# A change to a kernel

A Trainium2 kernel in Tile for eight cores. Each change is traced through the code before it is run; then its result is given, and at the end why.

## The inputs

From the reference program:

~~~python
kernel_name = 'mk_prb_d1_jaxref_r4_564115'
~~~

The reference program's inputs, by name, type and shape, before any split over the cores:

~~~text
L0_attn_x: bfloat16 [8, 1024, 256]
L0_attn_Wq: bfloat16 [256, 256]
L0_attn_bq: bfloat16 [256]
L0_attn_Wk: bfloat16 [256, 256]
L0_attn_bk: bfloat16 [256]
L0_attn_Wv: bfloat16 [256, 256]
L0_attn_bv: bfloat16 [256]
L0_attn_Wo: bfloat16 [256, 256]
L0_attn_bo: bfloat16 [256]
L0_attn_g1: bfloat16 [256]
L0_attn_b1: bfloat16 [256]
L0_attn_W1: bfloat16 [256, 1024]
L0_attn_c1: bfloat16 [1024]
L0_attn_W2: bfloat16 [1024, 256]
L0_attn_c2: bfloat16 [256]
L0_attn_g2: bfloat16 [256]
L0_attn_b2: bfloat16 [256]
L0_ffn_gate_w: bfloat16 [8, 256]
L0_ffn_expert_w: bfloat16 [8, 256, 256]
~~~

## The kernel

This version passes the check below. Parts that the changes do not touch are left out, as marked.

~~~python
import ml_dtypes
import numpy as np
from concourse import bass, mybir
from concourse.libnrt import (
    PhysicalAddress,
    get_dma_mask_from_physical,
    logical_to_physical_core_id,
)
BF = mybir.dt.bfloat16
F32 = mybir.dt.float32
I32 = mybir.dt.int32
U32 = mybir.dt.uint32
ALU = mybir.AluOpType
ACTF = mybir.ActivationFunctionType
AX = mybir.AxisListType
S, D, H, HD, FFN, E, NT = 1024, 256, 16, 16, 1024, 8, 8
WIN = 160
PAD = 64
EPS = 1e-5
RANGE = -20
PRO = (64, 0)
def input_shard_spec():
    return {"L0_attn_x": (("core_a", "core_b", "hbm"), None, None)}
def _tables(nc):
    p = np.arange(128)[:, None]
    c = np.arange(32)[None, :]
    first = np.zeros((128, 128), np.float32)
    first[0] = 1.0
    tab = np.concatenate(
        [
            np.eye(128),
            c >= p % 32,
            c <= p % 32,
            first,
            np.broadcast_to(E - np.arange(E), (128, E)),
            (p % 64) // 16 == np.arange(4)[None, :],
            p < np.arange(128)[None, :],
            np.ones((128, 128)),
            np.broadcast_to(128 * np.arange(8), (128, 8)),
            np.broadcast_to(128 * np.tril(np.ones((8, 8)), -1).reshape(-1), (128, 64)),
            np.broadcast_to(np.arange(16), (128, 16)),
        ],
        axis=1,
    )
    return nc.inline_tensor(tab.astype(ml_dtypes.bfloat16), name="tab")
def _band(nc):
    d = np.arange(640)[None, :] - 256 - np.arange(128)[:, None]
    return nc.inline_tensor(np.where(np.abs(d) <= 64, 0.0, -1e30).astype(np.float32), name="band")
def kernel(tc, ins, outs):
    nc = tc.nc
    out = outs[0]
    x = ins["L0_attn_x"]
    V, A, P, PE, SP = nc.vector, nc.scalar, nc.gpsimd, nc.tensor, nc.sync
    from contextlib import ExitStack
    es = ExitStack()
    with es:
        cp = es.enter_context(tc.sbuf_pool(name="const", bufs=1))
        wk = es.enter_context(tc.sbuf_pool(name="work", bufs=3))
        ps_s = es.enter_context(tc.psum_pool(name="ps_s", bufs=2))
        ps_m = es.enter_context(tc.psum_pool(name="ps_m", bufs=2))
        ps_av = es.enter_context(tc.psum_pool(name="ps_av", bufs=2))
        es.enter_context(tc.manual_schedule(engines={mybir.EngineType.Pool, mybir.EngineType.SP}))
        def ct(shape, dt, name):
            return cp.tile(shape, dt, name=name)
        def zero(eng, ap):
            eng.memset(ap.bitcast(F32), 0.0)
# ... lines 67 to 69 left out
        A.dma_start(out=tab[:], in_=_tables(nc)[:, :])
        for c in range(4):
            SP.dma_start(out=xt[:, 2 * c : 2 * c + 2, :], in_=xv[:, 2 * c : 2 * c + 2, :])
        def load_w(name, kt, n, eng):
            t = ct([128, kt, n], BF, name)
            eng.dma_start(out=t[:], in_=ins[name][:, :].rearrange("(k p) n -> p k n", p=128))
            return t
        ident = tab[:, 0:128]
        tri = tab[:, 128:192].rearrange("p (a c) -> p a c", a=2)
        firstrow = tab[:, 192:320]
# ... lines 80 to 86 left out
        Wq = load_w("L0_attn_Wq", 2, D, A)
        Wv = load_w("L0_attn_Wv", 2, D, SP)
        def load_pp(name, k):
            t = ct([128, k], BF, name + "_b")
            SP.dma_start(out=t[:], in_=ins[name][:].rearrange("(k p) -> p k", p=128))
            return t
        def load_bc(name):
            t = ct([128, D], BF, name + "_r")
            SP.dma_start(out=t[:], in_=ins[name][:].partition_broadcast(128))
            return t
        def load_row(name):
            t = ct([1, D], BF, name + "_r")
            SP.dma_start(out=t[:], in_=ins[name][:].unsqueeze(0))
            return t
        bqb = load_pp("L0_attn_bq", 2)
        Wo = load_w("L0_attn_Wo", 2, D, SP)
        bvb = load_pp("L0_attn_bv", 2)
        bo = load_row("L0_attn_bo")
        gw = ct([E, D], BF, "gw")
        SP.dma_start(out=gw[:], in_=ins["L0_ffn_gate_w"][:, :])
        ew = ct([128, E, 2, D], BF, "ew")
        ewv = ins["L0_ffn_expert_w"][:, :, :].rearrange("e (f p) h -> p e f h", p=128)
        for c in range(2):
            SP.dma_start(out=ew[:, 4 * c : 4 * c + 4], in_=ewv[:, 4 * c : 4 * c + 4])
        W1 = load_w("L0_attn_W1", 2, FFN, SP)
        b1b = load_pp("L0_attn_b1", 2)
        g1b = load_pp("L0_attn_g1", 2)
# ... lines 114 to 117 left out
        g2 = load_bc("L0_attn_g2")
        W2 = load_w("L0_attn_W2", 8, D, SP)
        kx = ct([128, 2, 2, 16, 4, 32], BF, "kx")
        vs = ct([128, 4, NT, 4, 17], BF, "vs")
        vbdf = [ct([128, 4352], BF, f"vbd{hf}") for hf in range(2)]
        vbd = [v[:].rearrange("p (i s t g d) -> p i s t g d", i=4, s=4, t=4, g=4) for v in vbdf]
        qT = ct([128, 2, S + 2 * PAD], BF, "qT")
        nhalf = ct([128, 8], F32, "nhalf")
        epst = ct([128, 1], F32, "epst")
# ... lines 127 to 132 left out
        es_at = ExitStack()
        atp = es_at.enter_context(tc.sbuf_pool(name="attn", bufs=1))
        NPT = 4
        PT = [atp.tile([128, 2, 4, 576], BF, name=f"PT{i}") for i in range(NPT)]
# ... lines 137 to 158 left out
        NJ = 15
        xs = nc.dram_tensor("xs", [NJ * 128, D], BF)
        ys = nc.dram_tensor("ys", [NJ * 128, D], BF)
        SP.dma_start(out=xs[:, :].rearrange("(j p) d -> p j d", p=128),
                     in_=wz[:, 0:D].unsqueeze(1).to_broadcast([128, NJ, D]))
        wps = ps_av.tile([128, 512], F32, name="av")
        for n in range(26):
            PE.matmul(wps[:], lhsT=wz[:, 0:128], rhs=wz[:], start=True, stop=True)
        mv0 = [wk.tile([128, 2, 2], F32, name=f"mv0{c}") for c in range(4)]
        sds = {}
        def ln0_stats(c):
            for j in range(2):
                st = wk.tile([128, 6], F32, name="st0")
                V.bn_stats(out=st[:], in_=xt[:, 2 * c + j, :])
                V.bn_aggr(out=mv0[c][:, j, :], in_=st[:])
            sds[c] = wk.tile([128, 2], F32, name="sd")
            A.activation(sds[c][:], mv0[c][:, :, 1], ACTF.Sqrt, bias=epst[:])
            if c == 3:
                A.activation(dummy[:, 2:4], sds[c][:], ACTF.Exp, scale=-1.0)
        def ln0_apply(c):
            V.reciprocal(out=mv0[c][:, :, 1], in_=sds[c][:])
            tp = ps_m.tile([128, 2, 256], BF, name="mm")
# ... lines 181 to 192 left out
        def proj(hf):
            cs = slice(512 * hf, 512 * hf + 512)
            for pt in range(2):
                pk = ps_s.tile([128, 2, 512], F32, name="s")
# ... lines 197 to 200 left out
                kT = wk.tile([128, 16, 32], BF, name="kT")
# ... lines 202 to 206 left out
        def vproj(t):
            pv = ps_av.tile([128, 4, 4, 16], F32, name="av")
            for k in range(2):
                PE.matmul(pv[:], lhsT=xnT[:, k, 128 * t : 128 * t + 128],
                          rhs=Wv[:, k, :].rearrange("p (g i d) -> p i g d", g=4, i=4),
                          start=k == 0, stop=k == 1)
            if t % 2:
                A.copy(vs[:, :, t, :, 0:16], pv[:])
            else:
                V.tensor_copy(vs[:, :, t, :, 0:16], pv[:])
        vdram = [nc.dram_tensor(f"vdram{hf}", [128, 1088], BF) for hf in range(2)]
        def vspread(hf):
            ts = slice(4 * hf, 4 * hf + 4)
            SP.dma_start(out=vdram[hf].rearrange("p (i t n) -> p i t n", i=4, t=4),
                         in_=vs[:, :, ts].rearrange("p i t g d -> p i t (g d)"))
            for i in range(4):
                SP.dma_start(
                    out=vbd[hf][32 * i : 32 * i + 32, i].rearrange("j s t g d -> j s (t g d)"),
                    in_=vdram[hf].rearrange("(s j) (i n) -> j i s n", s=4, i=4)[:, i])
# ... lines 226 to 230 left out
        xsb = ct([128, NJ, D], BF, "xsb")
        def gate_scores():
            gp = ps_m.tile([128, 2, E], BF, name="mm")
# ... lines 234 to 236 left out
            sc = ps_m.tile([128, NT, E], F32, name="mm")
# ... lines 238 to 241 left out
            scs = wk.tile([128, NT, E], F32, name="scs")
            V.tensor_copy(scs[:], sc[:])
            mx = wk.tile([128, NT], F32, name="mx")
            V.tensor_reduce(out=mx[:], in_=scs[:], axis=AX.X, op=ALU.max)
            eq = wk.tile([128, NT, E], F32, name="eq")
# ... lines 247 to 249 left out
            code = wk.tile([128, NT], F32, name="code")
            V.tensor_reduce(out=code[:], in_=eq[:], axis=AX.X, op=ALU.max)
            V.tensor_tensor(out=oh[:, 0:NT, :], in0=code[:].unsqueeze(2).to_broadcast([128, NT, E]), in1=eb, op=ALU.is_equal)
        def gate_sort():
            rk = ps_m.tile([128, NT + 1, E], F32, name="mm")
# ... lines 255 to 258 left out
            rks = wk.tile([128, NT + 1, E], F32, name="rks")
            V.tensor_copy(rks[:], rk[:])
            w = wk.tile([128, 16, E], F32, name="gw0")
            tl = wk.tile([128, E], F32, name="tl")
# ... lines 263 to 265 left out
            bs = wk.tile([128, E], F32, name="bs")
            V.tensor_tensor(out=w[:, 0:E, :], in0=below, in1=tl[:].unsqueeze(1).to_broadcast([128, E, E]), op=ALU.mult)
            V.tensor_reduce(out=bs[:], in_=w[:, 0:E, :], axis=AX.X, op=ALU.add)
            po = wk.tile([128, NT, E], F32, name="po")
            V.tensor_tensor(out=po[:], in0=rks[:, 0:NT, :], in1=bs[:].unsqueeze(1).to_broadcast([128, NT, E]), op=ALU.add)
            V.tensor_tensor(out=po[:], in0=po[:], in1=oh[:, 0:NT, :], op=ALU.mult)
            pos = wk.tile([128, NT], F32, name="pos")
# ... lines 273 to 282 left out
            en = wk.tile([1, E], F32, name="en")
# ... lines 284 to 287 left out
            te = wk.tile([1, 16], F32, name="te")
# ... lines 289 to 291 left out
        def load_sorted():
            for h in range(2):
                js = slice(8 * h, min(8 * h + 8, NJ))
                SP.dma_start(out=xsb[:, js, :], in_=xs[:, :].rearrange("(j p) d -> p j d", p=128)[:, js])
        weT = ct([128, E, 2, D], BF, "weT")
        xnb = ct([128, NT, D], BF, "xnb")
        base = ct([128, NT, D], BF, "base")
        c1f = ct([128, 8], F32, "c1f")
        W1g = ct([128, 2, FFN], BF, "W1g")
        dg1 = ct([128, 2, 128], BF, "dg1")
        def fold_wo():
            ro = wk.tile([128, D], BF, name="ro")
            rp = ps_m.tile([128, D], F32, name="mm")
            for k in range(2):
                PE.matmul(rp[:], lhsT=bvb[:, k : k + 1].to_broadcast([128, 128]), rhs=Wo[:, k, :],
                          start=k == 0, stop=False)
            PE.matmul(rp[:], lhsT=firstrow[0:1, :], rhs=bo[:], start=False, stop=True)
            A.copy(ro[:], rp[:])
            V.tensor_tensor(out=xnb[:], in0=xn[:], in1=ro[:].unsqueeze(1).to_broadcast([128, NT, D]), op=ALU.add)
        def fold_w1():
            c1p = ps_m.tile([128, 8], F32, name="mm")
            for f in range(8):
                for k in range(2):
                    PE.matmul(c1p[:, f : f + 1], lhsT=W1[:, k, 128 * f : 128 * f + 128], rhs=b1b[:, k : k + 1],
                              start=k == 0, stop=k == 1)
            V.tensor_tensor(out=c1f[:], in0=c1p[:], in1=c1[:], op=ALU.add)
            for k in range(2):
                V.tensor_scalar_mul(W1g[:, k, :], W1[:, k, :], g1[:, k : k + 1])
                V.tensor_scalar_mul(dg1[:, k, :], ident, g1[:, k : k + 1])
        def we_transpose(e):
            tp = ps_m.tile([128, 2, D], BF, name="mm")
            for k in range(2):
                for f in range(2):
                    PE.transpose(tp[:, k, 128 * f : 128 * f + 128], ew[:, e, f, 128 * k : 128 * k + 128], ident)
            if e % 2:
                A.copy(weT[:, e], tp[:])
            else:
                V.tensor_copy(weT[:, e], tp[:])
        def base_all():
            V.tensor_tensor(out=base[:], in0=xn[:], in1=xt[:], op=ALU.add)
            V.tensor_tensor(out=base[:], in0=base[:], in1=b2[:].unsqueeze(1).to_broadcast([128, NT, D]), op=ALU.add)
        n1T = ct([128, 2, S], BF, "n1T")
        rec = ct([128, NT, H], F32, "rec")
        obs, ots, us, mvs = {}, {}, {}, {}
        def pwin(tb, pr):
            return PT[tb % NPT][:, pr].rearrange("p g (k c) -> p g k c", c=288)[:, :, :, PRO[pr] : PRO[pr] + WIN]
        def scores(tb, pr, pt):
            v = pwin(tb, pr)
            sp = ps_s.tile([128, 2, 512], F32, name="s")
            for kk in range(2):
                kb = 4 * tb + 2 * pr + kk
                w0 = 32 * kb
                for rr in range(2):
                    PE.matmul(
                        sp[:, rr, WIN * kk : WIN * kk + WIN],
                        lhsT=kx[64 * rr : 64 * rr + 64, kb // 16, pt, kb % 16].rearrange("p i j -> p (i j)"),
                        rhs=qT[64 * rr : 64 * rr + 64, pt, w0 : w0 + WIN],
                        start=True, stop=True,
                    )
            A.activation(v[:, 2 * pt : 2 * pt + 2],
                         sp[:, :, 0 : 2 * WIN].rearrange("p r (k c) -> p r k c", c=WIN),
                         ACTF.Exp, scale=0.25)
        def mask(tb, pr):
            v = pwin(tb, pr)
            for a in range(2):
                V.tensor_tensor(
                    out=v[:, :, :, 128 * a : 128 * a + 32], in0=v[:, :, :, 128 * a : 128 * a + 32],
                    in1=tri[:, a, :].unsqueeze(1).unsqueeze(1).to_broadcast([128, 4, 2, 32]), op=ALU.mult)
        def attend(t, g, av):
            kbs = list(range(max(0, 4 * t - 2), min(31, 4 * t + 5) + 1))
            for n, kb in enumerate(kbs):
                tb, kk = kb // 4, kb % 4
                half = t - (tb - 1 if kk < 2 else tb)
                c0 = 256 * (kk % 2) + 128 * half
                PE.matmul(av[:, g], lhsT=PT[tb % NPT][:, kk // 2, g, c0 : c0 + 128],
                          rhs=vbd[kb // 16][:, :, kb % 4, kb // 4 % 4, g, :], start=n == 0, stop=n == len(kbs) - 1)
        def norm(t, av):
            avv = av[:].rearrange("p g i d -> p (g i) d")
            V.reciprocal(out=rec[:, t, :].unsqueeze(2), in_=avv[:, :, 16:17])
            obs[t] = wk.tile([128, H, HD], BF, name="ob")
            V.tensor_tensor(out=obs[t][:], in0=avv[:, :, 0:16],
                            in1=rec[:, t, :].unsqueeze(2).to_broadcast([128, H, HD]), op=ALU.mult)
        def o_transpose(t):
            tp = ps_m.tile([128, 2, 128], BF, name="mm")
            ob = obs[t][:].rearrange("p h d -> p (h d)")
            for k in range(2):
                PE.transpose(tp[:, k, :], ob[:, 128 * k : 128 * k + 128], ident)
            ots[t] = wk.tile([128, 2, 128], BF, name="OT")
            A.copy(ots[t][:], tp[:])
        def o_proj(t):
            pa = ps_m.tile([128, D], F32, name="mm")
            for k in range(2):
                PE.matmul(pa[:], lhsT=ots[t][:, k, :], rhs=Wo[:, k, :], start=k == 0, stop=k == 1)
            us[t] = wk.tile([128, D], F32, name="u")
            V.tensor_tensor(out=us[t][:], in0=pa[:], in1=xnb[:, t, :], op=ALU.add)
            st = wk.tile([128, 6], F32, name="st1")
            mvs[t] = wk.tile([128, 2], F32, name="mv1")
            V.bn_stats(out=st[:], in_=us[t][:])
            V.bn_aggr(out=mvs[t][:], in_=st[:])
            V.tensor_scalar_add(mvs[t][:, 1:2], mvs[t][:, 1:2], EPS)
            P.tensor_tensor(out=mvs[t][:, 1:2], in0=mvs[t][:, 1:2], in1=nhalf[:, 0:1], op=ALU.pow)
        n1s = {}
        def ln1(t):
            n1s[t] = wk.tile([128, D], BF, name="n1")
            V.tensor_scalar(out=n1s[t][:], in0=us[t][:], scalar1=mvs[t][:, 0:1], scalar2=mvs[t][:, 1:2],
                            op0=ALU.subtract, op1=ALU.mult)
        def n1_transpose(t):
            th = ps_m.tile([128, 2, 128], BF, name="mm")
            for k in range(2):
                PE.transpose(th[:, k, :], n1s[t][:, 128 * k : 128 * k + 128], ident)
            A.copy(n1T[:, :, 128 * t : 128 * t + 128], th[:])
        moe = ct([128, NT, D], BF, "moe")
        ysb = ct([128, NJ, D], BF, "ysb")
        xsTs = {}
        regs = []
        def load_experts():
            _, vals = nc.values_load_multi_w_load_instructions(
                tei[0:1, 0:NJ], engines=[mybir.EngineType.PE], min_val=0, max_val=E - 1,
                skip_runtime_bounds_check_because="clamped to E - 1 above, and a sum of 0/1 flags is not negative")
            regs.extend(vals)
        def job_transpose(j):
            tp = ps_m.tile([128, 2, 128], BF, name="mm")
            for k in range(2):
                PE.transpose(tp[:, k, :], xsb[:, j, 128 * k : 128 * k + 128], ident)
            xsTs[j] = wk.tile([128, 2, 128], BF, name="xsT")
            A.copy(xsTs[j][:], tp[:])
        def job_matmul(j):
            pm = ps_m.tile([128, D], F32, name="mm")
            for k in range(2):
                PE.matmul(pm[:], lhsT=xsTs[j][:, k, :], rhs=weT[:, bass.ds(regs[j], 1), k, :],
                          start=k == 0, stop=k == 1)
            V.tensor_copy(ysb[:, j, :], pm[:])
        def expert_out():
            SP.dma_start(out=ys[:, :].rearrange("(j p) d -> p j d", p=128), in_=ysb[:])
        def expert_gather(t):
            P.indirect_dma_start(
                out=moe[:, t, :], out_offset=None,
                in_=ys[:, :], in_offset=bass.IndirectOffsetOnAxis(ap=posi[:, t : t + 1], axis=0))
        ln0_stats(0)
        ln0_stats(1)
# ... lines 432 to 448 left out
        for tb in range(2):
            for pr in range(2):
                for pt in range(2):
                    scores(tb, pr, pt)
                mask(tb, pr)
                if tb == 1 and pr == 0:
                    fold_wo()
        jobs = list(range(NJ))
        pend = []
        def job_step():
            if jobs:
                j = jobs.pop(0)
                job_transpose(j)
                pend.append(j)
            if len(pend) > 1 or (pend and not jobs):
                job_matmul(pend.pop(0))
        okc = ct([128, NT], F32, "okc")
        flag = ct([1, 1], I32, "flag")
        def guard_tile(t):
            lo = wk.tile([128, H], F32, name="lo")
            V.tensor_single_scalar(lo[:], rec[:, t, :], 2.0**-RANGE, op=ALU.is_ge)
            V.scalar_tensor_tensor(out=lo[:], in0=rec[:, t, :], scalar=2.0**RANGE, in1=lo[:],
                                   op0=ALU.is_le, op1=ALU.mult)
            V.tensor_reduce(out=okc[:, t : t + 1], in_=lo[:], axis=AX.X, op=ALU.add)
        def guard_flag():
            okb = wk.tile([128, NT], BF, name="okb")
            V.tensor_copy(okb[:], okc[:])
            cnt = ps_m.tile([1, NT], F32, name="mm")
            PE.matmul(cnt[:], lhsT=ones[:, 0:1], rhs=okb[:], start=True, stop=True)
            cs = wk.tile([1, 1], F32, name="cs")
            V.tensor_reduce(out=cs[:], in_=cnt[:], axis=AX.X, op=ALU.add)
            V.tensor_copy(flag[:], cs[:])
        GT = ct([128, 4, 8, 256], BF, "GT")
        def ffn1(c):
            for f2 in range(4):
                pf = ps_s.tile([128, 2, 512], F32, name="s")
                for w in range(2):
                    f = 2 * f2 + w
                    for k in range(2):
                        PE.matmul(pf[:, w, 0:256], lhsT=W1g[:, k, 128 * f : 128 * f + 128],
                                  rhs=n1T[:, k, 256 * c : 256 * c + 256], start=k == 0, stop=k == 1)
                for w in range(2):
                    f = 2 * f2 + w
                    A.activation(GT[:, c, f, :], pf[:, w, 0:256], ACTF.Gelu_apprx_tanh, bias=c1f[:, f : f + 1])
        def safe_attention(chunks):
            with tc.sbuf_pool(name="safe", bufs=1) as sf:
                bias = sf.tile([128, 640], F32, name="bias")
                A.dma_start(out=bias[:], in_=_band(nc)[:, :])
                qc = sf.tile([128, 128], BF, name="qc")
                kc = sf.tile([128, 3, 4, 32], BF, name="kc")
                vc = sf.tile([128, 3, 2, 17], BF, name="vc")
                bc = sf.tile([128, 384], F32, name="bc")
                sc = sf.tile([128, 2, 384], F32, name="sc")
                mx = sf.tile([128, 2], F32, name="smx")
                pb = sf.tile([128, 2, 384], BF, name="pb")
                pT = sf.tile([128, 2, 384], BF, name="pT")
                rc = sf.tile([128, 2], F32, name="rc")
                ob = sf.tile([128, 4, 4, HD], BF, name="sob")
                oT = sf.tile([128, 2, 128], BF, name="soT")
                u = sf.tile([128, D], F32, name="su")
                st = sf.tile([128, 6], F32, name="sst")
                mv = sf.tile([128, 2], F32, name="smv")
                n1 = sf.tile([128, D], BF, name="sn1")
                def bound(v, hi):
                    return v.with_bounds(min_val=0, max_val=hi)
                with tc.For_i(0, NT, 1) as t:
                    T0 = bound(t - ((t + 7) >> 3) - ((t + 1) >> 3), NT - 3)
                    V.tensor_copy(bc[:], bias[:, bass.ds(bound((T0 - t) * 128 + 256, 256), 384)])
                    with tc.For_i(0, 8, 1) as n:
                        pt, i = bound(n >> 2, 1), bound(n % 4, 3)
                        V.tensor_copy(qc[:], qT[:, bass.ds(pt, 1), bass.ds(t * 128 + PAD, 128)]
                                      .rearrange("p o q -> p (o q)"))
                        for c in range(3):
                            Tc = T0 + c
                            V.tensor_copy(kc[:, c], kx[:, bass.ds(bound(Tc >> 2, 1), 1), bass.ds(pt, 1),
                                                       bass.ds(bound((Tc % 4) * 4, 12), 4), bass.ds(i, 1), :]
                                          .rearrange("p a b k i j -> p (a b k) (i j)"))
                        V.tensor_copy(vc[:], vs[:, bass.ds(i, 1), bass.ds(T0, 3), bass.ds(bound(pt * 2, 2), 2), :]
                                      .rearrange("p o t g d -> p (o t) g d"))
                        sp = ps_s.tile([128, 2, 512], F32, name="s")
                        for rr in range(2):
                            rows = slice(64 * rr, 64 * rr + 64)
                            PE.matmul(sp[:, rr, 0:384], lhsT=qc[rows], rhs=kc[rows], start=True, stop=True)
                        V.scalar_tensor_tensor(out=sc[:], in0=sp[:, :, 0:384], scalar=0.25,
                                               in1=bc[:].unsqueeze(1).to_broadcast([128, 2, 384]),
                                               op0=ALU.mult, op1=ALU.add)
                        V.tensor_reduce(out=mx[:], in_=sc[:], axis=AX.X, op=ALU.max)
                        V.tensor_tensor(out=sc[:], in0=sc[:],
                                        in1=mx[:].unsqueeze(2).to_broadcast([128, 2, 384]), op=ALU.subtract)
                        A.activation(pb[:], sc[:], ACTF.Exp)
                        tp = ps_m.tile([128, 2, 384], BF, name="mm")
                        for rr in range(2):
                            for c in range(3):
                                cs = slice(128 * c, 128 * c + 128)
                                PE.transpose(tp[:, rr, cs], pb[:, rr, cs], ident)
                        V.tensor_copy(pT[:], tp[:])
                        av = ps_av.tile([128, 2, 17], F32, name="av")
                        for rr in range(2):
                            for c in range(3):
                                PE.matmul(av[:, rr], lhsT=pT[:, rr, 128 * c : 128 * c + 128],
                                          rhs=vc[:, c, rr, :], start=c == 0, stop=c == 2)
                        V.reciprocal(out=rc[:].unsqueeze(2), in_=av[:, :, 16:17])
                        V.tensor_tensor(out=ob[:, bass.ds(bound(pt * 2, 2), 2), bass.ds(i, 1), :]
                                        .rearrange("p g o d -> p g (o d)"), in0=av[:, :, 0:16],
                                        in1=rc[:].unsqueeze(2).to_broadcast([128, 2, HD]), op=ALU.mult)
                    tp = ps_m.tile([128, 2, 128], BF, name="mm")
                    obf = ob[:].rearrange("p g i d -> p (g i d)")
                    for k in range(2):
                        PE.transpose(tp[:, k, :], obf[:, 128 * k : 128 * k + 128], ident)
                    V.tensor_copy(oT[:], tp[:])
                    pa = ps_m.tile([128, D], F32, name="mm")
                    for k in range(2):
                        PE.matmul(pa[:], lhsT=oT[:, k, :], rhs=Wo[:, k, :], start=k == 0, stop=k == 1)
                    V.tensor_tensor(out=u[:], in0=pa[:], in1=xnb[:, bass.ds(t, 1), :].rearrange("p o d -> p (o d)"), op=ALU.add)
                    V.bn_stats(out=st[:], in_=u[:])
                    V.bn_aggr(out=mv[:], in_=st[:])
                    V.tensor_scalar_add(mv[:, 1:2], mv[:, 1:2], EPS)
                    P.tensor_tensor(out=mv[:, 1:2], in0=mv[:, 1:2], in1=nhalf[:, 0:1], op=ALU.pow)
                    V.tensor_scalar(out=n1[:], in0=u[:], scalar1=mv[:, 0:1], scalar2=mv[:, 1:2],
                                    op0=ALU.subtract, op1=ALU.mult)
                    th = ps_m.tile([128, 2, 128], BF, name="mm")
                    for k in range(2):
                        PE.transpose(th[:, k, :], n1[:, 128 * k : 128 * k + 128], ident)
                    V.tensor_copy(n1T[:, :, bass.ds(t * 128, 128)], th[:])
                if chunks:
                    n1c = sf.tile([128, 2, 256], BF, name="n1c")
                    w1c = sf.tile([128, 2, 128], BF, name="w1c")
                    b1c = sf.tile([128, 1], F32, name="b1c")
                    with tc.For_i(0, 8 * chunks, 1) as n:
                        c, f = bound(n >> 3, chunks - 1), bound(n % 8, 7)
                        V.tensor_copy(n1c[:], n1T[:, :, bass.ds(bound(c * 256, 256 * chunks - 256), 256)])
                        V.tensor_copy(w1c[:], W1g[:, :, bass.ds(bound(f * 128, 896), 128)])
                        V.tensor_copy(b1c[:], c1f[:, bass.ds(f, 1)])
                        pf = ps_m.tile([128, 256], F32, name="mm")
                        for k in range(2):
                            PE.matmul(pf[:], lhsT=w1c[:, k, :], rhs=n1c[:, k], start=k == 0, stop=k == 1)
                        A.activation(GT[:, bass.ds(c, 1), bass.ds(f, 1), :].rearrange("p a b n -> p (a b n)"), pf[:],
                                     ACTF.Gelu_apprx_tanh, bias=b1c[:])
        for t in range(NT + 2):
            if t < NT:
                av = ps_av.tile([128, 4, 4, 17], F32, name="av")
            if t == 3:
                load_experts()
            for h in range(2):
                if t + 2 < NT:
                    scores(t + 2, h, 0)
                    scores(t + 2, h, 1)
                if h == 0 and 1 <= t <= NT:
                    o_transpose(t - 1)
                if t < NT:
                    attend(t, 2 * h, av)
                if h == 0 and 1 <= t <= NT:
                    o_proj(t - 1)
                if h == 1 and 2 <= t:
                    ln1(t - 2)
                if t < 4:
                    we_transpose(2 * t + h)
                if t == 4 and h == 0:
                    fold_w1()
                if t == 5 and h == 0:
                    base_all()
                if t + 2 < NT:
                    mask(t + 2, h)
                if t >= 3:
                    job_step()
                if t < NT:
                    attend(t, 2 * h + 1, av)
                if t >= 3:
                    job_step()
            if 2 <= t:
                n1_transpose(t - 2)
            if t >= 7:
                ffn1(t - 7)
            if t < NT:
                norm(t, av)
                guard_tile(t)
                if t == NT - 1:
                    guard_flag()
        while jobs or pend:
            job_step()
        expert_out()
        es_at.close()
        good = nc.values_load(flag[0:1, 0:1], min_val=0, max_val=S * H,
                              skip_runtime_bounds_check_because="a sum of S * H flags that are 0 or 1")
        with tc.If(good < S * H):
            safe_attention(3)
        fin = ct([128, NT, D], BF, "fin")
        recv = nc.dram_tensor("recv", [128, 8, NT, D], BF)
        def rest_of(t):
            V.tensor_tensor(out=base[:, t, :], in0=base[:, t, :], in1=moe[:, t, :], op=ALU.add)
        parts = [[0, 1], [2, 3], [4, 5], [6], [7]]
        mv2, p2s = {}, {}
        def ffn2_mm(c):
            tiles = parts[c]
            n = len(tiles)
            mv2[c] = mv = wk.tile([128, 2, 2], F32, name="mv2")
            p2s[c] = []
            for j, t in enumerate(tiles):
                p2 = (ps_av if c % 2 else ps_m).tile([128, D], F32, name="av" if c % 2 else "mm")
                p2s[c].append(p2)
                PE.matmul(p2[:], lhsT=firstrow[0:1, :], rhs=cb1[:], start=True, stop=False)
                for k in range(2):
                    PE.matmul(p2[:, 128 * k : 128 * k + 128], lhsT=n1T[:, k, 128 * t : 128 * t + 128],
                              rhs=dg1[:, k, :], start=False, stop=False)
                for f in range(8):
                    PE.matmul(p2[:], lhsT=GT[:, t // 2, f, 128 * (t % 2) : 128 * (t % 2) + 128], rhs=W2[:, f, :],
                              start=False, stop=f == 7)
                st = wk.tile([128, 6], F32, name="st2")
                V.bn_stats(out=st[:], in_=p2[:])
                V.bn_aggr(out=mv[:, j, :], in_=st[:])
            V.tensor_scalar_add(mv[:, 0:n, 1], mv[:, 0:n, 1], EPS)
        def ffn2_pow(c):
            n = len(parts[c])
            P.tensor_tensor(out=mv2[c][:, 0:n, 1], in0=mv2[c][:, 0:n, 1], in1=nhalf[:, 0:n], op=ALU.pow)
        def ffn2_fin(c):
            tiles, mv = parts[c], mv2[c]
            n = len(tiles)
            for t in tiles:
                rest_of(t)
            for j, t in enumerate(tiles):
                n2 = wk.tile([128, D], BF, name="n2")
                if j:
                    nm = wk.tile([128, 1], F32, name="nm")
                    V.scalar_tensor_tensor(out=nm[:], in0=mv[:, j, 0:1], scalar=-1.0, in1=mv[:, j, 1:2],
                                           op0=ALU.mult, op1=ALU.mult)
                    A.activation(n2[:], p2s[c][j][:], ACTF.Identity, scale=mv[:, j, 1:2], bias=nm[:])
                else:
                    V.tensor_scalar(out=n2[:], in0=p2s[c][j][:], scalar1=mv[:, j, 0:1], scalar2=mv[:, j, 1:2],
                                    op0=ALU.subtract, op1=ALU.mult)
                V.tensor_tensor(out=n2[:], in0=n2[:], in1=g2[:], op=ALU.mult)
                V.tensor_tensor(out=fin[:, t, :], in0=n2[:], in1=base[:, t, :], op=ALU.add)
            SP.dma_start(out=out[0].rearrange("(t p) d -> p t d", p=128)[:, tiles[0] : tiles[0] + n],
                         in_=fin[:, tiles[0] : tiles[0] + n])
        def gather(cc, c):
            tiles = parts[c]
            ts = slice(tiles[0], tiles[-1] + 1)
            for arm in tc.SwitchCoreId([mybir.EngineType.Pool, mybir.EngineType.SP], n=256):
                node = arm.logical // 128
                r = arm.logical % 8
                lead = arm.logical % 128 - r
                dst = logical_to_physical_core_id(lead, node, trn_type="TRN2")
                if r == 0:
                    total = 0
                    for q in range(1, 8):
                        src = logical_to_physical_core_id(lead + q, node, trn_type="TRN2")
                        total += bin(get_dma_mask_from_physical(src, dst)).count("1")
                    cc.wait_inc(cc.sems[c], total, acquire=[recv[:, :, ts]])
                    for t in tiles:
                        SP.dma_start(
                            out=out[1:8].rearrange("q (t p) d -> p t q d", p=128)[:, t],
                            in_=recv[:, 1:8, t])
                else:
                    pa = PhysicalAddress.from_phys(dst)
                    mask = get_dma_mask_from_physical(arm.pa.phys, dst)
                    cc.remote_dma(
                        recv[:, r, ts], fin[:, ts],
                        remote_sem=cc.sems[c], pid=pa.pnc, routing_id=pa.rid, dma_engine_mask=mask)
        with tc.collective(replica_groups=[list(range(8))], shared_outs=[recv[:]], sems=len(parts)) as cc:
            cc.wait_entry_barrier(synchronizes=[recv[:]])
            for t in range(4):
                expert_gather(t)
            ffn2_mm(0)
            ffn2_pow(0)
            for t in range(4, 8):
                expert_gather(t)
            ffn2_mm(1)
            ffn2_pow(1)
            ffn2_fin(0)
            gather(cc, 0)
            ffn1(3)
            ffn2_mm(2)
            ffn2_pow(2)
            ffn2_fin(1)
            gather(cc, 1)
            ffn2_mm(3)
            ffn2_mm(4)
            ffn2_pow(3)
            ffn2_fin(2)
            gather(cc, 2)
            ffn2_fin(3)
            ffn2_pow(4)
            gather(cc, 3)
            ffn2_fin(4)
            gather(cc, 4)
~~~

## The check

Each version is built for the chip and then run in the instruction-level simulator with its race detector on. The run must end, and the outputs must be finite and agree with the reference within bounds. A version can fail by a data race, a semaphore race, a deadlock, NaN or inf, wrong values, a read of memory that it has not written, or a refusal by the build. The simulator fills memory that was never written with NaN and refuses most reads of bytes that still belong to an earlier tile. Tile gives a tile its slot at its first write; tiles of one tag take their slots in the order in which the code first writes them, while other ready work may be reordered; a deadlock over slots is found when the kernel is built.

## Change 1, to the kernel above

~~~diff
--- before.py
+++ after.py
@@ -45,7 +45,7 @@
     return nc.inline_tensor(tab.astype(ml_dtypes.bfloat16), name="tab")
 def _band(nc):
     d = np.arange(640)[None, :] - 256 - np.arange(128)[:, None]
-    return nc.inline_tensor(np.where(np.abs(d) <= 64, 0.0, -1e30).astype(np.float32), name="band")
+    return nc.inline_tensor(np.where(np.abs(d) <= 64, 0.0, -1e30).astype(ml_dtypes.bfloat16), name="band")
 def kernel(tc, ins, outs):
     nc = tc.nc
     out = outs[0]
@@ -409,20 +409,25 @@
                 tei[0:1, 0:NJ], engines=[mybir.EngineType.PE], min_val=0, max_val=E - 1,
                 skip_runtime_bounds_check_because="clamped to E - 1 above, and a sum of 0/1 flags is not negative")
             regs.extend(vals)
-        def job_transpose(j):
-            tp = ps_m.tile([128, 2, 128], BF, name="mm")
-            for k in range(2):
-                PE.transpose(tp[:, k, :], xsb[:, j, 128 * k : 128 * k + 128], ident)
-            xsTs[j] = wk.tile([128, 2, 128], BF, name="xsT")
-            A.copy(xsTs[j][:], tp[:])
-        def job_matmul(j):
-            pm = ps_m.tile([128, D], F32, name="mm")
-            for k in range(2):
-                PE.matmul(pm[:], lhsT=xsTs[j][:, k, :], rhs=weT[:, bass.ds(regs[j], 1), k, :],
-                          start=k == 0, stop=k == 1)
-            V.tensor_copy(ysb[:, j, :], pm[:])
-        def expert_out():
-            SP.dma_start(out=ys[:, :].rearrange("(j p) d -> p j d", p=128), in_=ysb[:])
+        def job_transpose(p):
+            n = min(2, NJ - 2 * p)
+            tp = ps_m.tile([128, 2, 2, 128], BF, name="mm")
+            for q in range(n):
+                for k in range(2):
+                    PE.transpose(tp[:, q, k, :], xsb[:, 2 * p + q, 128 * k : 128 * k + 128], ident)
+            xsTs[p] = wk.tile([128, 2, 2, 128], BF, name="xsT")
+            A.copy(xsTs[p][:, 0:n], tp[:, 0:n])
+        def job_matmul(p):
+            n = min(2, NJ - 2 * p)
+            pm = ps_m.tile([128, 2, D], F32, name="mm")
+            for q in range(n):
+                for k in range(2):
+                    PE.matmul(pm[:, q], lhsT=xsTs[p][:, q, k, :], rhs=weT[:, bass.ds(regs[2 * p + q], 1), k, :],
+                              start=k == 0, stop=k == 1)
+            V.tensor_copy(ysb[:, 2 * p : 2 * p + n, :], pm[:, 0:n])
+            if p in (3, 7):
+                js = slice(8 * (p // 4), 2 * p + n)
+                SP.dma_start(out=ys[:, :].rearrange("(j p) d -> p j d", p=128)[:, js], in_=ysb[:, js])
         def expert_gather(t):
             P.indirect_dma_start(
                 out=moe[:, t, :], out_offset=None,
@@ -453,7 +458,7 @@
                 mask(tb, pr)
                 if tb == 1 and pr == 0:
                     fold_wo()
-        jobs = list(range(NJ))
+        jobs = list(range(8))
         pend = []
         def job_step():
             if jobs:
@@ -478,6 +483,7 @@
             cs = wk.tile([1, 1], F32, name="cs")
             V.tensor_reduce(out=cs[:], in_=cnt[:], axis=AX.X, op=ALU.add)
             V.tensor_copy(flag[:], cs[:])
+        band = _band(nc)
         GT = ct([128, 4, 8, 256], BF, "GT")
         def ffn1(c):
             for f2 in range(4):
@@ -492,31 +498,35 @@
                     A.activation(GT[:, c, f, :], pf[:, w, 0:256], ACTF.Gelu_apprx_tanh, bias=c1f[:, f : f + 1])
         def safe_attention(chunks):
             with tc.sbuf_pool(name="safe", bufs=1) as sf:
-                bias = sf.tile([128, 640], F32, name="bias")
-                A.dma_start(out=bias[:], in_=_band(nc)[:, :])
-                qc = sf.tile([128, 128], BF, name="qc")
-                kc = sf.tile([128, 3, 4, 32], BF, name="kc")
+                ef = ew[:].rearrange("p e f h -> p (e f h)")
+                bc = ef[:, 0:768].bitcast(F32)
+                u = ef[:, 768:1280].bitcast(F32)
+                kc = ef[:, 1280:1664].rearrange("p (c b j) -> p c b j", c=3, b=4)
+                qc = ef[:, 1664:1792]
+                ob = ef[:, 1792:2048].rearrange("p (g i d) -> p g i d", g=4, i=4)
+                oT = ef[:, 2048:2304].rearrange("p (k q) -> p k q", k=2)
+                n1 = ef[:, 2304:2560]
+                n1c = ef[:, 2560:3072].rearrange("p (k q) -> p k q", k=2)
+                w1c = ef[:, 3072:3328].rearrange("p (k q) -> p k q", k=2)
+                xf = xsb[:].rearrange("p j d -> p (j d)")
+                sc = xf[:, 0:1536].bitcast(F32).rearrange("p (r n) -> p r n", r=2)
+                pb = xf[:, 1536:2304].rearrange("p (r n) -> p r n", r=2)
+                pT = xf[:, 2304:3072].rearrange("p (r n) -> p r n", r=2)
+                bias = xf[:, 3072:3712]
+                A.dma_start(out=bias, in_=band[:, :])
                 vc = sf.tile([128, 3, 2, 17], BF, name="vc")
-                bc = sf.tile([128, 384], F32, name="bc")
-                sc = sf.tile([128, 2, 384], F32, name="sc")
                 mx = sf.tile([128, 2], F32, name="smx")
-                pb = sf.tile([128, 2, 384], BF, name="pb")
-                pT = sf.tile([128, 2, 384], BF, name="pT")
                 rc = sf.tile([128, 2], F32, name="rc")
-                ob = sf.tile([128, 4, 4, HD], BF, name="sob")
-                oT = sf.tile([128, 2, 128], BF, name="soT")
-                u = sf.tile([128, D], F32, name="su")
                 st = sf.tile([128, 6], F32, name="sst")
                 mv = sf.tile([128, 2], F32, name="smv")
-                n1 = sf.tile([128, D], BF, name="sn1")
                 def bound(v, hi):
                     return v.with_bounds(min_val=0, max_val=hi)
                 with tc.For_i(0, NT, 1) as t:
                     T0 = bound(t - ((t + 7) >> 3) - ((t + 1) >> 3), NT - 3)
-                    V.tensor_copy(bc[:], bias[:, bass.ds(bound((T0 - t) * 128 + 256, 256), 384)])
+                    V.tensor_copy(bc, bias[:, bass.ds(bound((T0 - t) * 128 + 256, 256), 384)])
                     with tc.For_i(0, 8, 1) as n:
                         pt, i = bound(n >> 2, 1), bound(n % 4, 3)
-                        V.tensor_copy(qc[:], qT[:, bass.ds(pt, 1), bass.ds(t * 128 + PAD, 128)]
+                        V.tensor_copy(qc, qT[:, bass.ds(pt, 1), bass.ds(t * 128 + PAD, 128)]
                                       .rearrange("p o q -> p (o q)"))
                         for c in range(3):
                             Tc = T0 + c
@@ -529,19 +539,19 @@
                         for rr in range(2):
                             rows = slice(64 * rr, 64 * rr + 64)
                             PE.matmul(sp[:, rr, 0:384], lhsT=qc[rows], rhs=kc[rows], start=True, stop=True)
-                        V.scalar_tensor_tensor(out=sc[:], in0=sp[:, :, 0:384], scalar=0.25,
-                                               in1=bc[:].unsqueeze(1).to_broadcast([128, 2, 384]),
+                        V.scalar_tensor_tensor(out=sc, in0=sp[:, :, 0:384], scalar=0.25,
+                                               in1=bc.unsqueeze(1).to_broadcast([128, 2, 384]),
                                                op0=ALU.mult, op1=ALU.add)
-                        V.tensor_reduce(out=mx[:], in_=sc[:], axis=AX.X, op=ALU.max)
-                        V.tensor_tensor(out=sc[:], in0=sc[:],
+                        V.tensor_reduce(out=mx[:], in_=sc, axis=AX.X, op=ALU.max)
+                        V.tensor_tensor(out=sc, in0=sc,
                                         in1=mx[:].unsqueeze(2).to_broadcast([128, 2, 384]), op=ALU.subtract)
-                        A.activation(pb[:], sc[:], ACTF.Exp)
+                        A.activation(pb, sc, ACTF.Exp)
                         tp = ps_m.tile([128, 2, 384], BF, name="mm")
                         for rr in range(2):
                             for c in range(3):
                                 cs = slice(128 * c, 128 * c + 128)
                                 PE.transpose(tp[:, rr, cs], pb[:, rr, cs], ident)
-                        V.tensor_copy(pT[:], tp[:])
+                        V.tensor_copy(pT, tp[:])
                         av = ps_av.tile([128, 2, 17], F32, name="av")
                         for rr in range(2):
                             for c in range(3):
@@ -552,86 +562,36 @@
                                         .rearrange("p g o d -> p g (o d)"), in0=av[:, :, 0:16],
                                         in1=rc[:].unsqueeze(2).to_broadcast([128, 2, HD]), op=ALU.mult)
                     tp = ps_m.tile([128, 2, 128], BF, name="mm")
-                    obf = ob[:].rearrange("p g i d -> p (g i d)")
+                    obf = ob.rearrange("p g i d -> p (g i d)")
                     for k in range(2):
                         PE.transpose(tp[:, k, :], obf[:, 128 * k : 128 * k + 128], ident)
-                    V.tensor_copy(oT[:], tp[:])
+                    V.tensor_copy(oT, tp[:])
                     pa = ps_m.tile([128, D], F32, name="mm")
                     for k in range(2):
                         PE.matmul(pa[:], lhsT=oT[:, k, :], rhs=Wo[:, k, :], start=k == 0, stop=k == 1)
-                    V.tensor_tensor(out=u[:], in0=pa[:], in1=xnb[:, bass.ds(t, 1), :].rearrange("p o d -> p (o d)"), op=ALU.add)
-                    V.bn_stats(out=st[:], in_=u[:])
+                    V.tensor_tensor(out=u, in0=pa[:], in1=xnb[:, bass.ds(t, 1), :].rearrange("p o d -> p (o d)"), op=ALU.add)
+                    V.bn_stats(out=st[:], in_=u)
                     V.bn_aggr(out=mv[:], in_=st[:])
                     V.tensor_scalar_add(mv[:, 1:2], mv[:, 1:2], EPS)
                     P.tensor_tensor(out=mv[:, 1:2], in0=mv[:, 1:2], in1=nhalf[:, 0:1], op=ALU.pow)
-                    V.tensor_scalar(out=n1[:], in0=u[:], scalar1=mv[:, 0:1], scalar2=mv[:, 1:2],
+                    V.tensor_scalar(out=n1, in0=u, scalar1=mv[:, 0:1], scalar2=mv[:, 1:2],
                                     op0=ALU.subtract, op1=ALU.mult)
                     th = ps_m.tile([128, 2, 128], BF, name="mm")
                     for k in range(2):
                         PE.transpose(th[:, k, :], n1[:, 128 * k : 128 * k + 128], ident)
                     V.tensor_copy(n1T[:, :, bass.ds(t * 128, 128)], th[:])
                 if chunks:
-                    n1c = sf.tile([128, 2, 256], BF, name="n1c")
-                    w1c = sf.tile([128, 2, 128], BF, name="w1c")
                     b1c = sf.tile([128, 1], F32, name="b1c")
                     with tc.For_i(0, 8 * chunks, 1) as n:
                         c, f = bound(n >> 3, chunks - 1), bound(n % 8, 7)
-                        V.tensor_copy(n1c[:], n1T[:, :, bass.ds(bound(c * 256, 256 * chunks - 256), 256)])
-                        V.tensor_copy(w1c[:], W1g[:, :, bass.ds(bound(f * 128, 896), 128)])
+                        V.tensor_copy(n1c, n1T[:, :, bass.ds(bound(c * 256, 256 * chunks - 256), 256)])
+                        V.tensor_copy(w1c, W1g[:, :, bass.ds(bound(f * 128, 896), 128)])
                         V.tensor_copy(b1c[:], c1f[:, bass.ds(f, 1)])
                         pf = ps_m.tile([128, 256], F32, name="mm")
                         for k in range(2):
                             PE.matmul(pf[:], lhsT=w1c[:, k, :], rhs=n1c[:, k], start=k == 0, stop=k == 1)
                         A.activation(GT[:, bass.ds(c, 1), bass.ds(f, 1), :].rearrange("p a b n -> p (a b n)"), pf[:],
                                      ACTF.Gelu_apprx_tanh, bias=b1c[:])
-        for t in range(NT + 2):
-            if t < NT:
-                av = ps_av.tile([128, 4, 4, 17], F32, name="av")
-            if t == 3:
-                load_experts()
-            for h in range(2):
-                if t + 2 < NT:
-                    scores(t + 2, h, 0)
-                    scores(t + 2, h, 1)
-                if h == 0 and 1 <= t <= NT:
-                    o_transpose(t - 1)
-                if t < NT:
-                    attend(t, 2 * h, av)
-                if h == 0 and 1 <= t <= NT:
-                    o_proj(t - 1)
-                if h == 1 and 2 <= t:
-                    ln1(t - 2)
-                if t < 4:
-                    we_transpose(2 * t + h)
-                if t == 4 and h == 0:
-                    fold_w1()
-                if t == 5 and h == 0:
-                    base_all()
-                if t + 2 < NT:
-                    mask(t + 2, h)
-                if t >= 3:
-                    job_step()
-                if t < NT:
-                    attend(t, 2 * h + 1, av)
-                if t >= 3:
-                    job_step()
-            if 2 <= t:
-                n1_transpose(t - 2)
-            if t >= 7:
-                ffn1(t - 7)
-            if t < NT:
-                norm(t, av)
-                guard_tile(t)
-                if t == NT - 1:
-                    guard_flag()
-        while jobs or pend:
-            job_step()
-        expert_out()
-        es_at.close()
-        good = nc.values_load(flag[0:1, 0:1], min_val=0, max_val=S * H,
-                              skip_runtime_bounds_check_because="a sum of S * H flags that are 0 or 1")
-        with tc.If(good < S * H):
-            safe_attention(3)
         fin = ct([128, NT, D], BF, "fin")
         recv = nc.dram_tensor("recv", [128, 8, NT, D], BF)
         def rest_of(t):
@@ -703,30 +663,81 @@
                     cc.remote_dma(
                         recv[:, r, ts], fin[:, ts],
                         remote_sem=cc.sems[c], pid=pa.pnc, routing_id=pa.rid, dma_engine_mask=mask)
+        def step(t):
+            if t < NT:
+                av = ps_av.tile([128, 4, 4, 17], F32, name="av")
+            if t == 3:
+                load_experts()
+            for h in range(2):
+                if t + 2 < NT:
+                    scores(t + 2, h, 0)
+                    scores(t + 2, h, 1)
+                if h == 0 and 1 <= t <= NT:
+                    o_transpose(t - 1)
+                if t < NT:
+                    attend(t, 2 * h, av)
+                if h == 0 and 1 <= t <= NT:
+                    o_proj(t - 1)
+                if h == 1 and 2 <= t:
+                    ln1(t - 2)
+                if t < 4:
+                    we_transpose(2 * t + h)
+                if t == 4 and h == 0:
+                    fold_w1()
+                if t == 5 and h == 0:
+                    base_all()
+                if t + 2 < NT:
+                    mask(t + 2, h)
+                for _ in range({3: 1, 4: 2, 5: 2, 6: 1}.get(t, 0)):
+                    job_step()
+                if t < NT:
+                    attend(t, 2 * h + 1, av)
+            if 2 <= t:
+                n1_transpose(t - 2)
+            if t < NT:
+                norm(t, av)
+                guard_tile(t)
+            if t == NT - 1:
+                guard_flag()
+        for t in range(7):
+            step(t)
         with tc.collective(replica_groups=[list(range(8))], shared_outs=[recv[:]], sems=len(parts)) as cc:
             cc.wait_entry_barrier(synchronizes=[recv[:]])
+            step(7)
+            ffn1(0)
             for t in range(4):
                 expert_gather(t)
+            step(8)
+            ffn1(1)
+            for t in range(4, 6):
+                expert_gather(t)
+            step(9)
+            for t in range(6, 8):
+                expert_gather(t)
+            ffn1(2)
+            good = nc.values_load(flag[0:1, 0:1], min_val=0, max_val=S * H,
+                                  skip_runtime_bounds_check_because="a sum of S * H flags that are 0 or 1")
+            with tc.If(good < S * H):
+                safe_attention(3)
             ffn2_mm(0)
             ffn2_pow(0)
-            for t in range(4, 8):
-                expert_gather(t)
             ffn2_mm(1)
+            ffn2_fin(0)
             ffn2_pow(1)
-            ffn2_fin(0)
             gather(cc, 0)
             ffn1(3)
+            ffn2_fin(1)
+            gather(cc, 1)
             ffn2_mm(2)
             ffn2_pow(2)
-            ffn2_fin(1)
-            gather(cc, 1)
+            ffn2_fin(2)
             ffn2_mm(3)
             ffn2_mm(4)
+            gather(cc, 2)
             ffn2_pow(3)
-            ffn2_fin(2)
-            gather(cc, 2)
             ffn2_fin(3)
             ffn2_pow(4)
             gather(cc, 3)
             ffn2_fin(4)
             gather(cc, 4)
+        es_at.close()
~~~

### Trace

1. The diff in order.
   - `_band` becomes bf16.
   - `job_transpose`/`job_matmul` handle pairs: PSUM tag "mm", `xsT`, and `ysb` stored to `ys` in two DMAs. `expert_out` is gone and `jobs` is `range(8)`.
   - `band` is created earlier.
   - `safe_attention` keeps most scratch as views of `ew` and `xsb`.
   - The attention loop becomes `step(t)`. Steps 7 to 9, the expert gathers, `ffn1(0..2)` and the `tc.If` run inside the collective.
   - The `ffn2_*` order changes, and `es_at.close()` moves to the end.

2. Do the job steps finish without the removed `while jobs or pend` loop? The table `{3: 1, 4: 2, 5: 2, 6: 1}` applies per `h`, giving 2, 4, 4, 2 = 12 calls. Call 1 transposes pair 0 only. Call 2 transposes pair 1 and multiplies pair 0. Call 8 transposes pair 7 and multiplies pair 6. Call 9 finds `jobs` empty with `pend` = [7] and multiplies it. That is call 9 of 12, at t = 5, h = 1.

3. Indices for pairs. Pair 0 has n = min(2, 15) = 2, jobs 0 and 1. Pair 3 covers 6 and 7, and pair 7 has n = min(2, 1) = 1, job 14. Stores: p = 3 gives `js` = slice(0, 8), p = 7 gives slice(8, 15). Together they write all 15 blocks of `ys`. On pair 7 only `tp[:, 0:1]`, `xsTs[p][:, 0:1]` and `pm[:, 0:1]` are written and read, so no unwritten half is touched.

4. PSUM for pairs. `tp` is 2·2·128·2 = 1024 bytes; `pm` is 2·256·4 = 2048 bytes, exactly one bank. Does the q = 1 `start` damage q = 0? The Trainium skill's PSUM page says a first matmul clears written-bits over the bank but leaves data. The q = 0 group has already had its k = 1 matmul and TensorE matmuls run in program order, so its sum stands.

5. Is `weT` complete before a dynamic expert index reads it? At t = 3, h = 0 the single call only transposes. At h = 1 `we_transpose(7)` precedes `job_step()`, whose matmul is the first reader. `load_experts()` comes earlier at t = 3. All eight slices are written first.

6. Scratch views. `ew` holds 8·2·256 = 4096 bf16; the views run 0, 768, 1280, 1664, 1792, 2048, 2304, 2560, 3072, 3328 with no overlap. `xsb` holds 15·256 = 3840; the views end at 1536, 2304, 3072, 3712. The fp32 views have 384, 256 and 768 elements, matching `bc`, `u` and `sc`, at offsets that are whole words. Element counts of `kc` (384), `ob` (256) and `n1c` (512) agree with their rearranges.

7. Are `ew` and `xsb` dead at the If? `ew` is last read by `we_transpose(7)` at t = 3, and `xsb` by pair 7 at t = 5. The If follows step 9, and the views are of the same tiles, so Tile orders the writes after those reads. Every view is written before being read: `bias` by DMA; `bc`, `qc`, `kc` by copies; `sc` by the scalar op; `ob` over all `pt`, `i` in the inner loop; `n1c`, `w1c` per trip.

8. The bias type. `band` and the view are both bf16, so the DMA on `A` does not cast, which the DMA page forbids on that queue. VectorE widens it into fp32 `bc`. In bf16, 0 is exact and -1e30 remains far below any score.

9. Does each FFN chunk have its `n1T` columns? Chunk 0 needs tiles 0 and 1, transposed in steps 2 and 3. Chunk 1 needs tiles 2 and 3 (steps 4, 5). Chunk 2 needs 4 and 5 (steps 6, 7) and runs after step 9. Chunk 3 needs 6 and 7 (steps 8, 9). If the fallback runs, it rewrites `n1T` and chunks 0 to 2 of `GT`; `ffn1(3)` and all `ffn2_mm` follow the If.

10. Slots for `ffn2`. `ffn2_mm(0)` takes both "mm" slots; `ffn2_mm(1)` takes both "av" slots. `ffn2_fin(0)` frees "mm" and `ffn2_fin(1)` frees "av". Part 2 then takes two "mm", and `ffn2_fin(2)` precedes `ffn2_mm(3)` ("av") and `ffn2_mm(4)` ("mm"). No first write waits on a reader coded after it. Tag "mv2" has three slots: `mv2[3]` reuses the first after `ffn2_fin(0)`, `mv2[4]` the second after `ffn2_fin(1)`.

11. Does each `ffn2_fin(c)` have its pow? Order: pow 0, fin 0, pow 1, fin 1, pow 2, fin 2, pow 3, fin 3, pow 4, fin 4. Each pow also follows its `ffn2_mm`.

12. Manual queues, Pool and SP. Pool meets the entry barrier, the pow of `o_proj(6)` in step 7, gathers 0 to 3, the pow of `o_proj(7)`, then the rest. The gathers need both `ys` stores, which SP issued in steps 4 and 5, before the collective, and `posi`, whose writer is in `gate_sort` lines left out. No Pool entry needs a later one.

13. Can core 0 hang? Its `cc.wait_inc` for chunk c needs only the seven senders' `remote_dma` of that chunk. Senders do not wait on core 0 after the entry barrier. Having `gather(cc, 1)` before `ffn2_pow(2)` delays core 0's work but closes no circle. `recv` is first touched in the gathers, after `wait_entry_barrier(synchronizes=[recv[:]])`.

14. Is the `tc.If` inside the collective harmful? `flag` is written by `guard_flag()` in step 7, before `values_load`. No transfer of this core is pending: `gather(cc, 0)` comes after. The loops' own semaphores are separate names from `cc.sems`. Whether the builder accepts a runtime branch with loops in that block is not shown by the code, though `SwitchCoreId` branches there already. This stays a residual risk.

15. Space. `atp` (4·2·4·576·2 = 36,864 bytes) now lives beside the safe pool, and `xsT` has grown by 3·512 = 1536. The safe pool falls to about 400 bytes. The constant tiles are partly left out, so no total can be formed; the printed ones, with estimates for the rest, lie near 200,000 of about 212,992 usable bytes. This is tight but not shown to overflow.

16. Weighing: no certain fault appears in order, extent or lifetime. The riskiest new access is the fallback's writes into `xsb` and `ew`; pair 7's transpose ending at t = 5 and `we_transpose(7)` at t = 3 close it. Residual doubt is a build refusal from space or the branch inside the collective. The forecast is a pass.

Verdict before the run: it passes the check (chance of passing: 73 in 100).

### Result

The version passed the check.

## Why change 1 passed

A near version produced NaN or inf:

~~~text
concourse.bass_interp.WorkerFailure: Worker process crashed during simulation: 1 (exit code 1), 2 (exit code 1), 3 (exit code 1), 4 (exit code 1), 5 (exit code 1), 6 (exit code 1), 7 (exit code 1)
Worker 1 raised bass_rust.NonfiniteError: ys has 12800 nan elements, 39.0625% of the runs that the gather moves
(The other workers' errors are in this exception's `raised`, and on stderr.)
~~~

From that version to this one:

~~~diff
--- before.py
+++ after.py
@@ -689,5 +689,5 @@
                 if t + 2 < NT:
                     mask(t + 2, h)
-                if 3 <= t <= 6:
+                for _ in range({3: 1, 4: 2, 5: 2, 6: 1}.get(t, 0)):
                     job_step()
                 if t < NT:
~~~

The place that could most easily have broken is the drain of the expert jobs. The change removes `while jobs or pend:` and `expert_out()`, and ties the second store of `ys` to pair 7 through `if p in (3, 7):` in `job_matmul`.

`job_step` multiplies one pair behind the one it transposes, so eight pairs need nine calls. The near version's `if 3 <= t <= 6:` makes one call per `h`, which is eight. The eighth transposes pair 7 and multiplies pair 6. Pair 7 stays in `pend`, so its store of blocks 8 to 14 is never issued.

The message fits. One `expert_gather` moves 128 rows of 256 elements, or 32,768; 12,800 of them is 39.0625%, exactly 50 whole rows that pointed into unwritten blocks of `ys`.

The passing line, `{3: 1, 4: 2, 5: 2, 6: 1}`, makes twelve calls. The ninth, at t = 5, h = 1, finds `jobs` empty, and `(pend and not jobs)` multiplies pair 7 and stores `slice(8, 15)`. Both stores come before the first gather, after `step(7)`.

The rule comes from the code: a pipeline one stage deep needs one call more than it has items. The check's never-written-is-NaN fill makes the omission visible.

On a chip. No chip run of this version is shown, and a pass in the simulator leaves that open.

The trace in hindsight. The forecast was right. Step 2 decided it: twelve calls against nine needed, with call 9 handling pair 7; step 3 adds that the two stores cover all 15 blocks.

Step 14's "No transfer of this core is pending" is false: all eight `expert_gather` DMAs are issued before the `tc.If`, and nothing printed before it waits for them all. The remote sends do come later. Step 13's delay is narrower than it says: `cc.wait_inc` only declares the count and holds no engine, so on core 0 only SP's reads of `recv`, and what SP has queued behind them, wait for it; `ffn2_pow(2)` on Pool does not.

Step 14's "separate names" for the loops' semaphores and step 15's total near 200,000 were guesses. Step 12 rested on left-out lines for `posi`. The pass settles the build doubts of both steps: the branch inside the collective is accepted and the space suffices. Whether any simulated run entered the fallback is not shown.

To carry over. When a software-pipelined loop loses its drain and gets a fixed count of calls, count the calls by hand against the items plus the pipeline's depth, and check that the last item's store is among them.
